# A change to a kernel

A Trainium2 kernel in Tile for eight cores. Each change is traced through the code before it is run; then its result is given, and at the end why.

## The kernel

This version passes the check below. Lines that stand in the diff are not repeated here, as marked.

~~~python
import numpy as np
import concourse.bass as bass
import concourse.tile as tile
from concourse import mybir
from concourse.libnrt import (
    PhysicalAddress,
# ... lines 7 to 12 stand in the diff
OP = mybir.AluOpType
ENG = mybir.EngineType
AX = mybir.AxisListType
N = 1024
C = 256
NQ = 256
P = 128
XW = 260
XO = 2
SCALE = 1.0 / 16.0
def input_shard_spec():
    return {"x": ("core_a", None, None, None)}
def _peer(arm, rank):
    phys = logical_to_physical_core_id(
        arm.logical - arm.logical % 8 + rank, arm.node_id_4, trn_type="TRN2"
    )
    pa = PhysicalAddress.from_phys(phys)
    return pa, get_dma_mask_from_physical(arm.pa.phys, phys)
def kernel(tc: tile.TileContext, ins: dict, outs: list) -> None:
    nc = tc.nc
    x = ins["x"].rearrange("b h w c -> (b h w) c")
    out = outs[0].rearrange("b h w c -> (b h w) c")
    W = [
        {k: ins[f"L0_conv_{k}"] for k in ("gamma", "beta", "bq", "bv", "bp", "wq", "wk", "wv", "wp")},
        {
            "gamma": ins["L1_conv_gn_gamma"], "beta": ins["L1_conv_gn_beta"],
            "bq": ins["L1_conv_bq"], "bv": ins["L1_conv_bv"], "bp": ins["L1_conv_bo"],
            "wq": ins["L1_conv_wq"], "wk": ins["L1_conv_wk"], "wv": ins["L1_conv_wv"],
            "wp": ins["L1_conv_wo"],
        },
# ... lines 43 to 117 stand in the diff
            for h in range(2):
# ... lines 119 to 379 stand in the diff
~~~

## The check

Each version is built for the chip and then run in the instruction-level simulator with its race detector on. The run must end, and the outputs must be finite and agree with the reference within bounds. A version can fail by a data race, a semaphore race, a deadlock, NaN or inf, wrong values, a read of memory that it has not written, or a refusal by the build. The simulator fills memory that was never written with NaN and refuses most reads of bytes that still belong to an earlier tile. Tile gives a tile its slot at its first write; tiles of one tag take their slots in the order in which the code first writes them, while other ready work may be reordered; a deadlock over slots is found when the kernel is built.

## Change 1, to the kernel above

~~~diff
--- before.py
+++ after.py
@@ -7,6 +7,7 @@
     get_dma_mask_from_physical,
     logical_to_physical_core_id,
 )
+from concourse.masks import make_identity
 BF = mybir.dt.bfloat16
 F32 = mybir.dt.float32
 ACTF = mybir.ActivationFunctionType
@@ -43,75 +44,85 @@
     ]
     EPS = [1e-5, 1e-6]
     VEC = ("gamma", "beta", "bq", "bv", "bp")
-    gmat = np.kron(np.eye(16), np.full((8, 8), 0.125)).astype(np.float32)
-    cst_np = np.concatenate([np.eye(P, dtype=np.float32), gmat], axis=1)
-    cst_d = nc.inline_tensor(cst_np, name="cst")
+    GA, BE, BQ, BV, BP = range(5)
+    gm_np = np.kron(np.eye(16), np.full((8, 8), 1.0 / (8 * N))).astype(np.float32)
+    gm_d = nc.inline_tensor(gm_np, name="gm")
     with (
         tc.sbuf_pool(name="sb", bufs=1) as sb,
-        tc.psum_pool(name="ps", bufs=4) as ps,
+        tc.psum_pool(name="ps", bufs=8) as ps,
+        tc.manual_schedule(),
     ):
-        def pt(name, shape=(P, 1024), dtype=F32):
+        def pt(name, shape, dtype=F32):
             return ps.tile(list(shape), dtype, name=name, tag="b")
+        def mm(o, l, r, start, stop, skip=False):
+            nc.tensor.matmul(o, l, r, start=start, stop=stop, skip_group_check=skip)
         xs = sb.tile([P, 8, XW], BF, name="xs")
+        xr = x.rearrange("(j p) c -> p j c", p=P)
+        w = [{k: sb.tile([P, 2, C], BF, name=f"{k}{L}") for k in ("wq", "wk", "wv", "wp")} for L in range(2)]
+        vrow = [sb.tile([5, C], BF, name=f"vrow{L}") for L in range(2)]
+        ident = sb.tile([P, P], BF, name="ident")
+        identf = sb.tile([P, P], F32, name="identf")
+        gm = sb.tile([P, P], F32, name="gm_sb")
+        ones = sb.tile([P, 512], BF, name="ones")
+        onesf = sb.tile([P, P], F32, name="onesf")
+        half = sb.tile([P, 2], F32, name="half")
+        def loadw(eng, L, k):
+            eng.dma_start(out=w[L][k][:], in_=W[L][k].rearrange("(h p) d -> p h d", p=P))
+        def loadx(q):
+            nc.sync.dma_start(out=xs[:, 2 * q:2 * q + 2, XO:XO + C], in_=xr[:, 2 * q:2 * q + 2, :])
+        nc.vector.memset(ident[:], 0.0)
+        nc.vector.memset(ones[:], 1.0)
         nc.vector.memset(xs[:, :, 1:2], 1.0)
         nc.vector.memset(xs[:, :, XO + C:XO + C + 1], 1.0)
-        xr = x.rearrange("(j p) c -> p j c", p=P)
-        w = [{}, {}]
-        for L in range(2):
-            for k in ("wq", "wk", "wv", "wp"):
-                w[L][k] = sb.tile([P, 2, C], BF, name=f"{k}{L}")
-        def loadw(eng, L, k):
-            eng.dma_start(out=w[L][k][:], in_=W[L][k].rearrange("(h p) d -> p h d", p=P))
-        cst = sb.tile([P, 2 * P], F32, name="cst_sb")
-        nc.gpsimd.dma_start(out=cst[:], in_=cst_d[:, :])
-        for q in range(4):
-            nc.sync.dma_start(out=xs[:, 2 * q:2 * q + 2, XO:XO + C], in_=xr[:, 2 * q:2 * q + 2, :])
-        loadw(nc.scalar, 0, "wk")
-        loadw(nc.scalar, 0, "wq")
-        vrow = [sb.tile([5, C], BF, name=f"vrow{L}") for L in range(2)]
-        for i, k in enumerate(VEC):
-            nc.gpsimd.dma_start(out=vrow[0][i:i + 1, :], in_=W[0][k][None, :])
-        loadw(nc.sync, 0, "wv")
-        loadw(nc.sync, 0, "wp")
-        for i, k in enumerate(VEC):
-            nc.gpsimd.dma_start(out=vrow[1][i:i + 1, :], in_=W[1][k][None, :])
+        nc.vector.memset(onesf[:], 1.0)
+        nc.vector.memset(half[:, 0:2], -0.5)
+        nc.scalar.preload_act_table_set("natural_log_exp_and_others")
+        loadx(0)
+        loadx(1)
+        loadx(2)
+        loadw(nc.sync, 0, "wk")
+        loadx(3)
+        for k in ("wq", "wv", "wp"):
+            loadw(nc.sync, 0, k)
         for k in ("wk", "wq", "wv", "wp"):
             loadw(nc.sync, 1, k)
-        gm = cst[:, P:2 * P]
-        identf = cst[:, 0:P]
-        ident = sb.tile([P, P], BF, name="ident")
-        nc.vector.tensor_copy(ident[:], identf)
-        ones = sb.tile([P, P], BF, name="ones")
-        nc.vector.memset(ones[:], 1.0)
-        onesf = sb.tile([P, P], F32, name="onesf")
-        nc.vector.memset(onesf[:], 1.0)
-        epsc = sb.tile([P, 2], F32, name="epsc")
-        nc.vector.memset(epsc[:, 0:1], EPS[0])
-        nc.vector.memset(epsc[:, 1:2], EPS[1])
-        nc.scalar.preload_act_table_set("natural_log_exp_and_others")
+        for i, k in enumerate(VEC):
+            nc.sync.dma_start(out=vrow[1][i:i + 1, :], in_=W[1][k][None, :])
+        make_identity(nc, ident[:], nomemset=True)
+        for i, k in enumerate(VEC):
+            if i == 3:
+                nc.gpsimd.dma_start(out=gm[:], in_=gm_d[:, :])
+            nc.gpsimd.dma_start(out=vrow[0][i:i + 1, :], in_=W[0][k][None, :])
+        nc.vector.tensor_copy(identf[:], ident[:])
         offv = (nc.vector.partition_id() % 4) * NQ
-        gpid = nc.gpsimd.partition_id() % 4
-        kT = [sb.tile([P, 2, NQ], BF, name=f"kT{k}") for k in range(4)]
+        kT = [sb.tile([P, 2, 2, P], BF, name=f"kT{k}") for k in range(4)]
         kX = [sb.tile([P, 2, C], BF, name=f"kX{k}") for k in range(4)]
-        kS = [sb.tile([P, 12], F32, name=f"kS{k}") for k in range(4)]
-        gat = [sb.tile([P, 2, C], BF, name=f"gat{r}") for r in range(8)]
-        def transpose(dst, src, name):
-            nc.tensor.transpose(dst, src, ident[:])
+        sall = sb.tile([P, 9, 4], F32, name="sall")
+        nc.vector.memset(sall[:, 8, 0:2], 0.0)
+        nc.vector.memset(sall[:, 8, 2:4], EPS[1] * N)
+        gat = sb.tile([P, 8, 2, C], BF, name="gat")
+        own = sb.tile([P, 2, C], BF, name="own")
+        wkT = [None, None]
+        wqT = [None, None]
+        wvT = [None, None]
         wqk = [sb.tile([P, 2, C], BF, name=f"wqk{L}") for L in range(2)]
         wvp = [sb.tile([P, 2, C], BF, name=f"wvp{L}") for L in range(2)]
+        wvpa = [sb.tile([P, 2, C], BF, name=f"wvpa{L}") for L in range(2)]
         rq = [sb.tile([P, 2], F32, name=f"rq{L}") for L in range(2)]
         vcol = [sb.tile([P, 2, 5], F32, name=f"vcol{L}") for L in range(2)]
         vcolb = [sb.tile([P, 2, 5], BF, name=f"vcolb{L}") for L in range(2)]
+        def evac(eng, dst, src):
+            if eng is nc.scalar:
+                nc.scalar.copy(dst, src)
+            else:
+                eng.tensor_copy(dst, src)
         def wtrans(L, k, eng):
             t = sb.tile([P, 2, C], BF, name=f"{k}T{L}")
             p = pt(f"p{k}T{L}", (P, 2, C), BF)
             for dh in range(2):
                 for ch in range(2):
-                    transpose(p[:, dh, ch * P:(ch + 1) * P], w[L][k][:, ch, dh * P:(dh + 1) * P], "w")
-            if eng is nc.scalar:
-                nc.scalar.copy(t[:], p[:])
-            else:
-                nc.vector.tensor_copy(t[:], p[:])
+                    nc.tensor.transpose(p[:, dh, ch * P:(ch + 1) * P], w[L][k][:, ch, dh * P:(dh + 1) * P], ident[:])
+            evac(eng, t[:], p[:])
             return t
         def vecs(L):
             p = pt(f"pv{L}", (P, 2, 6), BF)
@@ -119,261 +130,330 @@
                 nc.tensor.transpose(p[:, h, 0:5], vrow[L][:, h * P:(h + 1) * P], ident[0:5, 0:5])
             nc.vector.tensor_copy(vcol[L][:], p[:, :, 0:5])
             nc.vector.tensor_copy(vcolb[L][:], p[:, :, 0:5])
-        def wprep_qk(L):
-            wkT = wtrans(L, "wk", nc.scalar)
-            wqT = wtrans(L, "wq", nc.scalar)
-            p = pt(f"pwqk{L}", (P, 2, C))
+        def wprod(dst, lT, r, name, engs):
+            p = [pt(f"{name}{ch}", (P, C)) for ch in range(2)]
             for ch in range(2):
                 for dh in range(2):
-                    nc.tensor.matmul(p[:, ch, :], wqT[:, dh, ch * P:(ch + 1) * P], wkT[:, dh, :],
-                                     start=dh == 0, stop=dh == 1)
-            nc.scalar.copy(wqk[L][:], p[:])
+                    mm(p[ch][:], lT[:, dh, ch * P:(ch + 1) * P], r[:, dh, :], dh == 0, dh == 1)
+                evac(engs[ch], dst[:, ch, :], p[ch][:])
+        def qbias(L):
             pr = pt(f"prq{L}", (P, 2))
             for ch in range(2):
                 for dh in range(2):
-                    nc.tensor.matmul(pr[:, ch:ch + 1], wkT[:, dh, ch * P:(ch + 1) * P],
-                                     vcolb[L][:, dh, 2:3], start=dh == 0, stop=dh == 1)
+                    mm(pr[:, ch:ch + 1], wkT[L][:, dh, ch * P:(ch + 1) * P], vcolb[L][:, dh, BQ:BQ + 1], dh == 0, False)
+                for h in range(2):
+                    mm(pr[:, ch:ch + 1], wqk[L][:, h, ch * P:(ch + 1) * P], vcolb[L][:, h, BE:BE + 1], False, h == 1)
             nc.vector.tensor_copy(rq[L][:], pr[:])
-        def wprep_vp(L):
-            wvT = wtrans(L, "wv", nc.scalar)
-            p = pt(f"pwvp{L}", (P, 2, C))
-            for ch in range(2):
-                for dh in range(2):
-                    nc.tensor.matmul(p[:, ch, :], wvT[:, dh, ch * P:(ch + 1) * P], w[L]["wp"][:, dh, :],
-                                     start=dh == 0, stop=dh == 1)
-            nc.scalar.copy(wvp[L][:], p[:])
-        def affine(L, st):
-            pg = pt(f"pg{L}", (P, 2, 2))
-            nc.tensor.matmul(pg[:], gm, st[:], start=True, stop=True)
-            m2 = sb.tile([P, 2], F32, name=f"m2{L}")
-            nc.scalar.activation(m2[:], pg[:, :, 0], ACTF.Square)
-            var = sb.tile([P, 2], F32, name=f"var{L}")
-            nc.vector.tensor_tensor(out=var[:], in0=pg[:, :, 1], in1=m2[:], op=OP.subtract)
-            lnv = sb.tile([P, 2], F32, name=f"lnv{L}")
-            nc.scalar.activation(lnv[:], var[:], ACTF.Ln, bias=epsc[:, L:L + 1])
+        def affine(L, pgs):
+            nv = sb.tile([P, 2], F32, name=f"nv{L}")
             rstd = sb.tile([P, 2], F32, name=f"rstd{L}")
-            nc.scalar.activation(rstd[:], lnv[:], ACTF.Exp, scale=-0.5)
             a = sb.tile([P, 2], F32, name=f"a{L}")
-            nc.vector.tensor_mul(a[:], rstd[:], vcol[L][:, :, 0])
+            for h in range(2):
+                nc.vector.scalar_tensor_tensor(out=nv[:, h:h + 1], in0=pgs[:, h:h + 1], scalar=pgs[:, h:h + 1],
+                                               in1=pgs[:, 2 + h:3 + h], op0=OP.mult, op1=OP.subtract, reverse1=True)
+            nc.gpsimd.tensor_tensor(out=rstd[:], in0=nv[:], in1=half[:, 0:2], op=OP.pow)
+            nc.vector.tensor_mul(a[:], rstd[:], vcol[L][:, :, GA])
+            return a
+        def affine2(L, pgs, a):
+            rqa = sb.tile([P, 2], F32, name=f"rqa{L}")
             ma = sb.tile([P, 2], F32, name=f"ma{L}")
-            nc.vector.tensor_tensor(out=ma[:], in0=pg[:, :, 0], in1=a[:], op=OP.mult)
-            b = sb.tile([P, 2], F32, name=f"b{L}")
-            nc.vector.tensor_sub(b[:], vcol[L][:, :, 1], ma[:])
-            return a, b
-        def consts(L, b, want_col):
             bb = sb.tile([P, 2], BF, name=f"bb{L}")
-            nc.gpsimd.tensor_copy(bb[:], b[:])
-            bc = sb.tile([P, 3, 2, P], BF, name=f"bc{L}")
-            for h in range(2):
-                nc.gpsimd.tensor_scalar(out=bc[:, 0, h, :], in0=onesf[:], scalar1=b[:, h:h + 1],
+            nc.gpsimd.tensor_tensor(out=rqa[:], in0=rq[L][:], in1=a[:], op=OP.mult)
+            nc.gpsimd.tensor_tensor(out=ma[:], in0=pgs[:, 0:2], in1=a[:], op=OP.mult)
+            nc.gpsimd.tensor_tensor(out=bb[:], in0=vcol[L][:, :, BE], in1=ma[:], op=OP.subtract)
+            return rqa, bb
+        def scale_vp(L, a):
+            for h in range(2):
+                nc.gpsimd.tensor_scalar(out=wvpa[L][:, h, :], in0=wvp[L][:, h, :], scalar1=a[:, h:h + 1],
                                         scalar2=None, op0=OP.mult)
-                nc.gpsimd.tensor_scalar(out=bc[:, 1, h, :], in0=onesf[:], scalar1=vcol[L][:, h, 3:4],
-                                        scalar2=None, op0=OP.mult)
-                nc.gpsimd.tensor_scalar(out=bc[:, 2, h, :], in0=onesf[:], scalar1=vcol[L][:, h, 4:5],
-                                        scalar2=None, op0=OP.mult)
+        def row_const(L, bb):
             pr = pt(f"pcr{L}", (P, C))
             for h in range(2):
-                nc.tensor.matmul(pr[:], bc[:, 0, h, :], wvp[L][:, h, :], start=h == 0, stop=False)
-            for h in range(2):
-                nc.tensor.matmul(pr[:, h * P:(h + 1) * P], bc[:, 2, h, :], ident[:], start=False, stop=False,
-                                 skip_group_check=True)
-            for h in range(2):
-                nc.tensor.matmul(pr[:], bc[:, 1, h, :], w[L]["wp"][:, h, :], start=False, stop=h == 1)
-            cr = sb.tile([P, C], F32, name=f"cr{L}")
-            nc.scalar.copy(cr[:], pr[:])
-            if not want_col:
-                return cr, None
+                mm(pr[:], bb[:, h:h + 1].to_broadcast([P, P]), wvp[L][:, h, :], h == 0, False)
+            for h in range(2):
+                mm(pr[:, h * P:(h + 1) * P], vcolb[L][:, h, BP:BP + 1].to_broadcast([P, P]), ident[:], False, False, True)
+            for h in range(2):
+                mm(pr[:], vcolb[L][:, h, BV:BV + 1].to_broadcast([P, P]), w[L]["wp"][:, h, :], False, h == 1)
+            return pr
+        def col_const(L, bb):
             pc = pt(f"pcc{L}", (P, 2))
             for eh in range(2):
-                for h in range(2):
-                    nc.tensor.matmul(pc[:, eh:eh + 1], wvp[L][:, h, eh * P:(eh + 1) * P], bb[:, h:h + 1],
-                                     start=h == 0, stop=False)
-                for h in range(2):
-                    nc.tensor.matmul(pc[:, eh:eh + 1], w[L]["wp"][:, h, eh * P:(eh + 1) * P],
-                                     vcolb[L][:, h, 3:4], start=False, stop=h == 1)
-            cc_ = sb.tile([P, 2], F32, name=f"cc{L}")
-            nc.vector.tensor_tensor(out=cc_[:], in0=pc[:], in1=vcol[L][:, :, 4], op=OP.add)
-            return cr, cc_
-        def attention(L, a, b, xm, keysT, vals, s_chunks):
+                e = slice(eh * P, (eh + 1) * P)
+                for h in range(2):
+                    mm(pc[:, eh:eh + 1], wvp[L][:, h, e], bb[:, h:h + 1], h == 0, False)
+                for h in range(2):
+                    mm(pc[:, eh:eh + 1], w[L]["wp"][:, h, e], vcolb[L][:, h, BV:BV + 1], False, h == 1)
+            c = sb.tile([P, 2], F32, name=f"cc{L}")
+            nc.vector.tensor_tensor(out=c[:], in0=pc[:], in1=vcol[L][:, :, BP], op=OP.add)
+            return c
+        def queries(L, a, pgs, xm):
             xn = sb.tile([P, 2, NQ], BF, name=f"xn{L}")
-            for h in range(2):
-                nc.vector.tensor_scalar(out=xn[:, h, :], in0=xm(h), scalar1=a[:, h:h + 1],
-                                        scalar2=b[:, h:h + 1], op0=OP.mult, op1=OP.add)
             pq = pt(f"pq{L}", (P, 2, NQ))
+            for h in range(2):
+                nc.vector.tensor_scalar(out=xn[:, h, :], in0=xm(h), scalar1=pgs[:, h:h + 1],
+                                        scalar2=a[:, h:h + 1], op0=OP.subtract, op1=OP.mult)
+                for eh in range(2):
+                    mm(pq[:, eh, :], wqk[L][:, h, eh * P:(eh + 1) * P], xn[:, h, :],
+                       h == 0 and eh == 0, h == 1, True)
+            return pq
+        def queries2(L, a, rqa, pq):
             qT = sb.tile([P, 2, NQ], BF, name=f"qT{L}")
-            for eh in range(2):
-                for h in range(2):
-                    nc.tensor.matmul(pq[:, eh, :], wqk[L][:, h, eh * P:(eh + 1) * P], xn[:, h, :],
-                                     start=h == 0, stop=h == 1)
-                nc.vector.tensor_scalar(out=qT[:, eh, :], in0=pq[:, eh, :], scalar1=rq[L][:, eh:eh + 1],
-                                        scalar2=a[:, eh:eh + 1], op0=OP.add, op1=OP.mult)
-            zT = sb.tile([P, 2, NQ], BF, name=f"zT{L}")
-            S, ST, diag = [], [], []
-            for qt in range(2):
+            nc.vector.tensor_scalar(out=qT[:, 0, :], in0=pq[:, 0, :], scalar1=rq[L][:, 0:1],
+                                    scalar2=a[:, 0:1], op0=OP.add, op1=OP.mult)
+            nc.scalar.activation(qT[:, 1, :], pq[:, 1, :], ACTF.Identity, bias=rqa[:, 1:2], scale=a[:, 1:2])
+            return qT
+        class Att:
+            def __init__(s, L, qT, chunks, vals):
+                s.L, s.qT, s.chunks, s.vals = L, qT, chunks, vals
+                s.S, s.PT, s.l, s.nb, s.Pm, s.po = {}, {}, {}, {}, {}, {}
+                for qt in range(2):
+                    s.Pm[qt] = sb.tile([P, 8, P], BF, name=f"P{L}{qt}")
+                    s.PT[qt] = sb.tile([P, 8, P], BF, name=f"PT{L}{qt}")
+                    s.l[qt] = sb.tile([P, 2], F32, name=f"l{L}{qt}")
+                    s.nb[qt] = sb.tile([P, 4], F32, name=f"nb{L}{qt}")
+            def score(s, qt):
                 q = slice(qt * P, (qt + 1) * P)
-                s = pt(f"S{L}{qt}")
-                for (c0, cw, rhs) in s_chunks:
+                for g in range(2):
+                    t = pt(f"S{s.L}{qt}{g}", (P, 512))
+                    s.S[qt, g] = t
+                    first = True
                     for h in range(2):
-                        nc.tensor.matmul(s[:, c0:c0 + cw], qT[:, h, q], rhs(h), start=h == 0, stop=h == 1)
-                m = sb.tile([P, 1], F32, name=f"m{L}{qt}")
-                nc.vector.reduce_max(m[:], s[:], axis=AX.X)
-                dg = sb.tile([P, P], BF, name=f"dg{L}{qt}")
-                nc.vector.tensor_scalar(out=dg[:], in0=ident[:], scalar1=m[:], scalar2=-1.0,
-                                        op0=OP.mult, op1=OP.mult)
-                diag.append(dg)
-            for qt in range(2):
-                q = slice(qt * P, (qt + 1) * P)
-                st = pt(f"ST{L}{qt}", (P, 8, P))
-                for kt in range(8):
+                        for (c0, cw, rhs) in s.chunks[g]:
+                            mm(t[:, c0:c0 + cw], s.qT[:, h, q], rhs(h), first, h == 1, True)
+                            first = False
+            def rowmax(s, qt):
+                nb = s.nb[qt]
+                for g in range(2):
+                    nc.vector.reduce_max(nb[:, g:g + 1], s.S[qt, g][:], axis=AX.X)
+                nc.vector.tensor_scalar(out=nb[:, 2:3], in0=nb[:, 0:1], scalar1=nb[:, 1:2], scalar2=-SCALE,
+                                        op0=OP.max, op1=OP.mult)
+            def exp(s, qt):
+                for g in range(2):
+                    nc.scalar.activation(s.Pm[qt][:, 4 * g:4 * g + 4, :], s.S[qt, g][:].rearrange("p (k n) -> p k n", n=P),
+                                         ACTF.Exp, bias=s.nb[qt][:, 2:3], scale=SCALE, accum_out=s.l[qt][:, g:g + 1])
+            def trans(s, qt, g, eng):
+                if g == 0:
+                    s.pPT = pt(f"pPT{s.L}{qt}", (P, 8, P), BF)
+                k = slice(4 * g, 4 * g + 4)
+                for kt in range(4 * g, 4 * g + 4):
+                    nc.tensor.transpose(s.pPT[:, kt, :], s.Pm[qt][:, kt, :], ident[:])
+                evac(eng, s.PT[qt][:, k, :], s.pPT[:, k, :])
+            def pv(s, qt, g):
+                if g == 0:
+                    s.po[qt] = pt(f"po{s.L}{qt}", (P, 2, P))
+                for kt in range(4 * g, 4 * g + 4):
                     for h in range(2):
-                        nc.tensor.matmul(st[:, kt, :], keysT(h, kt), qT[:, h, q],
-                                         start=(kt % 4 == 0 and h == 0), stop=False, skip_group_check=True)
-                ST.append(st)
-            for qt in range(2):
-                q = slice(qt * P, (qt + 1) * P)
-                st = ST[qt]
-                for g in range(2):
-                    nc.tensor.matmul(st[:, 4 * g:4 * g + 4, :], ones[:],
-                                     diag[qt][:, None, :].to_broadcast([P, 4, P]),
-                                     start=False, stop=True, skip_group_check=True)
-                pT = sb.tile([P, 8, P], BF, name=f"pT{L}{qt}")
-                nc.scalar.activation(pT[:], st[:], ACTF.Exp, scale=SCALE)
-                po = pt(f"po{L}{qt}")
-                for kt in range(8):
-                    nc.tensor.matmul(po[:, 512:640], ones[:], pT[:, kt, :], start=kt == 0, stop=kt == 7)
-                for h in range(2):
-                    for kt in range(8):
-                        nc.tensor.matmul(po[:, h * P:(h + 1) * P], vals(kt, h), pT[:, kt, :],
-                                         start=kt == 0, stop=kt == 7)
-                rl = sb.tile([P, P], F32, name=f"rl{L}{qt}")
-                nc.vector.reciprocal(rl[:], po[:, 512:640])
-                for h in range(2):
-                    nc.vector.scalar_tensor_tensor(out=zT[:, h, q], in0=po[:, h * P:(h + 1) * P],
-                                                   scalar=a[:, h:h + 1], in1=rl[:], op0=OP.mult, op1=OP.mult)
-            return zT
+                        mm(s.po[qt][:, h, :], s.vals(kt, h), s.PT[qt][:, kt, :], kt == 0 and h == 0, kt == 7, True)
+            def recip(s, qt):
+                rl = sb.tile([P, 1], F32, name=f"rl{s.L}{qt}")
+                ls = sb.tile([P, 1], F32, name=f"ls{s.L}{qt}")
+                nc.vector.tensor_tensor(out=ls[:], in0=s.l[qt][:, 0:1], in1=s.l[qt][:, 1:2], op=OP.add)
+                nc.vector.reciprocal(rl[:], ls[:])
+                return rl
+        for i in range(4):
+            pw = pt(f"warm{i}", (P, 512))
+            mm(pw[:], ones[:, 0:P], ones[:], True, True)
+        xT = sb.tile([P, 2, N], BF, name="xT")
+        pG = pt("pG", (P, 2, C))
+        pGf = pG[:].rearrange("p h c -> p (h c)")
+        for q in range(4):
+            p = pt(f"pxT{q}", (P, 2, C), BF)
+            for jj in range(2):
+                j = 2 * q + jj
+                for h in range(2):
+                    nc.tensor.transpose(p[:, h, jj * P:(jj + 1) * P], xs[:, j, XO + h * P:XO + (h + 1) * P], ident[:])
+                for h in range(2):
+                    r0 = 1 if h == 0 else XO + P
+                    mm(pG[:, h, 0:P + 1], xs[:, j, XO + h * P:XO + (h + 1) * P], xs[:, j, r0:r0 + P + 1],
+                       j == 0 and h == 0, j == 7, True)
+            evac(nc.vector if q % 2 == 0 else nc.scalar, xT[:, :, q * C:(q + 1) * C], p[:])
+        st0 = sb.tile([P, 4], F32, name="st0")
+        junk = sb.tile([P, P], F32, name="junk")
+        nc.vector.tensor_copy(st0[:, 0:2], pGf[:, 0:C + P + 1:C + P])
+        for h in range(2):
+            d0 = 1 if h == 0 else 0
+            nc.vector.tensor_tensor_reduce(out=junk[:], in0=pG[:, h, d0:d0 + P], in1=identf[:], scale=1.0,
+                                           scalar=EPS[0] * N, op0=OP.mult, op1=OP.add, accum_out=st0[:, 2 + h:3 + h])
+        wkT[0] = wtrans(0, "wk", nc.scalar)
+        pg0 = pt("pg0", (P, 4))
+        mm(pg0[:], gm[:], st0[:], True, True)
+        wqT[0] = wtrans(0, "wq", nc.scalar)
+        vecs(0)
+        pgs0 = sb.tile([P, 4], F32, name="pgs0")
+        nc.vector.tensor_copy(pgs0[:], pg0[:])
+        a0 = affine(0, pgs0)
+        wprod(wqk[0], wqT[0], wkT[0], "pwqk0", (nc.scalar, nc.vector))
+        qbias(0)
         groups = [list(range(8))]
-        shared = [t[:] for t in kT[1:] + kX[1:] + kS[1:] + gat[1:]]
-        with tc.collective(replica_groups=groups, shared_outs=shared, sems=16) as cc:
-            sT, sX, sS, sG = cc.sems[0:3], cc.sems[3:6], cc.sems[6:9], cc.sems[9:16]
-            def exchange(tiles, sems):
-                for arm in tc.SwitchCoreId([ENG.Pool], n=128):
-                    rank = arm.logical % 8
-                    tr, taken = [], 0
-                    for k in range(1, 4):
-                        pa, mask = _peer(arm, rank ^ k)
-                        free = [e for e in range(16) if (mask & ~taken) >> e & 1][:5]
-                        assert len(free) == 5
-                        m = sum(1 << e for e in free)
-                        taken |= m
-                        tr.append(bass.RemoteDMATransfer(
-                            dma_engine_mask=m, src=tiles[0][:],
-                            dst=bass.Dst(tiles[k][:], rid=pa.rid, pnc=pa.pnc, write_sem=sems[k - 1].sem)))
-                    cc.remote_dma_fused(tr)
-                for k in range(1, 4):
-                    cc.wait_inc(sems[k - 1], 5, acquire=[tiles[k][:]])
-            xT = sb.tile([P, 2, N], BF, name="xT")
-            pG = [pt(f"pG{h}", (P, P + 1)) for h in range(2)]
-            for g in range(2):
-                p = pt(f"pxT{g}", (P, 2, 512), BF)
-                for jj in range(4):
-                    j = 4 * g + jj
+        shared = [t[:] for t in kT[1:] + kX[1:]] + [sall[:], gat[:]]
+        with tc.collective(replica_groups=groups, shared_outs=shared, sems=7) as cc:
+            sA0, sA1, sB, sX, sG0, sG1, sL = cc.sems
+            gpid = nc.gpsimd.partition_id() % 4
+            xoT = sb.tile([P, 2, NQ], BF, name="xoT")
+            xo = sb.tile([P, 2, C], BF, name="xo")
+            nc.gpsimd.tensor_copy(xoT[:], xT[:, :, bass.ds(gpid * NQ, NQ)])
+            pq0 = queries(0, a0, pgs0, lambda h: xT[:, h, bass.ds(offv, NQ)])
+            wvT[0] = wtrans(0, "wv", nc.scalar)
+            rqa0, bb0 = affine2(0, pgs0, a0)
+            qT0 = queries2(0, a0, rqa0, pq0)
+            A = Att(0, qT0,
+                    [[(0, 512, (lambda h, g=g: xT[:, h, g * 512:(g + 1) * 512]))] for g in range(2)],
+                    lambda kt, h: xs[:, kt, XO + h * P:XO + (h + 1) * P])
+            A.score(0)
+            wprod(wvp[0], wvT[0], w[0]["wp"], "pwvp0", (nc.scalar, nc.scalar))
+            scale_vp(0, a0)
+            A.score(1)
+            A.rowmax(0)
+            pcr0 = row_const(0, bb0)
+            cc0 = col_const(0, bb0)
+            A.exp(0)
+            A.rowmax(1)
+            def rl_bcast(qt):
+                rl = A.recip(qt)
+                dg = sb.tile([P, P], F32, name=f"dg{qt}")
+                nc.gpsimd.tensor_scalar(out=dg[:], in0=identf[:], scalar1=rl[:], scalar2=None, op0=OP.mult)
+                prl = pt(f"prl{qt}", (P, P))
+                mm(prl[:], onesf[:], dg[:], True, True)
+                rlb = sb.tile([P, P], F32, name=f"rlb{qt}")
+                nc.scalar.copy(rlb[:], prl[:])
+                return rlb
+            zT0 = sb.tile([P, 2, 2, P], BF, name="zT0")
+            r0 = sb.tile([P, 2, C], F32, name="r0")
+            cr0 = sb.tile([P, C], F32, name="cr0")
+            sq = sb.tile([P, P], BF, name="sq")
+            pxt = [None, None]
+            px1 = [None, None]
+            def z0(qt, rlb):
+                nc.vector.tensor_tensor(out=zT0[:, qt, :, :], in0=A.po[qt][:],
+                                        in1=rlb[:, None, :].to_broadcast([P, 2, P]), op=OP.mult)
+            def keys(qt):
+                pxt[qt] = pt(f"pxt{qt}", (P, 2, P))
+                for eh in range(2):
+                    mm(pxt[qt][:, eh, :], ident[:], xoT[:, eh, qt * P:(qt + 1) * P], eh == 0, False, True)
+                for eh in range(2):
                     for h in range(2):
-                        transpose(p[:, h, jj * P:(jj + 1) * P], xs[:, j, XO + h * P:XO + (h + 1) * P], "x")
-                    for h in range(2):
-                        r0 = 1 if h == 0 else XO + P
-                        nc.tensor.matmul(pG[h][:], xs[:, j, XO + h * P:XO + (h + 1) * P],
-                                         xs[:, j, r0:r0 + P + 1], start=j == 0, stop=j == 7)
-                nc.scalar.copy(xT[:, 0, g * 512:(g + 1) * 512], p[:, 0, :])
-                nc.vector.tensor_copy(xT[:, 1, g * 512:(g + 1) * 512], p[:, 1, :])
-            vecs(0)
-            st0 = sb.tile([P, 2, 2], F32, name="st0")
-            junk = sb.tile([P, P], F32, name="junk")
-            for h in range(2):
-                d0 = 1 if h == 0 else 0
-                s0 = 0 if h == 0 else P
-                nc.vector.tensor_tensor_reduce(out=junk[:], in0=pG[h][:, d0:d0 + P], in1=identf, scale=1.0 / N,
-                                               scalar=0.0, op0=OP.mult, op1=OP.add, accum_out=st0[:, h, 1:2])
-                nc.vector.tensor_scalar(out=st0[:, h, 0:1], in0=pG[h][:, s0:s0 + 1], scalar1=1.0 / N,
-                                        scalar2=None, op0=OP.mult)
-            wprep_qk(0)
-            a0, b0 = affine(0, st0)
-            wprep_vp(0)
-            cr0, cc0 = consts(0, b0, True)
-            r0 = sb.tile([P, 2, C], F32, name="r0")
-            rT0 = sb.tile([P, 2, NQ], F32, name="rT0")
+                        mm(pxt[qt][:, eh, :], wvpa[0][:, h, eh * P:(eh + 1) * P], zT0[:, qt, h, :], False, h == 1, True)
+                for eh in range(2):
+                    nc.vector.tensor_scalar(out=kT[0][:, qt, eh, :], in0=pxt[qt][:, eh, :], scalar1=cc0[:, eh:eh + 1],
+                                            scalar2=0.0, op0=OP.add, op1=OP.add, accum_out=sall[:, qt, eh:eh + 1])
+                    nc.scalar.activation(sq[:], pxt[qt][:, eh, :], ACTF.Square, bias=cc0[:, eh:eh + 1],
+                                         accum_out=sall[:, qt, 2 + eh:3 + eh])
+            def values(qt):
+                px1[qt] = pt(f"px1{qt}", (P, C))
+                for h in range(2):
+                    mm(px1[qt][:], zT0[:, qt, h, :], wvpa[0][:, h, :], h == 0, h == 1)
+                nc.vector.tensor_tensor(out=kX[0][:, qt, :], in0=px1[qt][:], in1=r0[:, qt, :], op=OP.add)
+            A.trans(0, 0, nc.vector)
+            A.trans(0, 1, nc.vector)
+            rlb0 = rl_bcast(0)
+            A.pv(0, 0)
+            A.exp(1)
+            A.trans(1, 0, nc.vector)
+            A.pv(0, 1)
+            z0(0, rlb0)
+            A.trans(1, 1, nc.scalar)
+            nc.scalar.copy(cr0[:], pcr0[:])
+            rlb1 = rl_bcast(1)
+            keys(0)
+            A.pv(1, 0)
+            A.pv(1, 1)
+            z0(1, rlb1)
+            keys(1)
             for t in range(2):
-                nc.gpsimd.tensor_tensor(out=r0[:, t, :], in0=xs[:, bass.ds(gpid * 2 + t, 1), XO:XO + C].squeeze(1)
-                                        if hasattr(xs[:, 0, :], "squeeze") else xs[:, bass.ds(gpid * 2 + t, 1), XO:XO + C],
+                nc.gpsimd.tensor_tensor(out=r0[:, t, :], in0=xs[:, bass.ds(gpid * 2 + t, 1), XO:XO + C].rearrange("p o c -> p (o c)"),
                                         in1=cr0[:], op=OP.add)
-            for h in range(2):
-                nc.gpsimd.tensor_scalar(out=rT0[:, h, :], in0=xT[:, h, bass.ds(gpid * NQ, NQ)],
-                                        scalar1=cc0[:, h:h + 1], scalar2=None, op0=OP.add)
-            zT0 = attention(
-                0, a0, b0,
-                lambda h: xT[:, h, bass.ds(offv, NQ)],
-                lambda h, kt: xT[:, h, kt * P:(kt + 1) * P],
-                lambda kt, h: xs[:, kt, XO + h * P:XO + (h + 1) * P],
-                [(c * 512, 512, (lambda h, c=c: xT[:, h, c * 512:(c + 1) * 512])) for c in range(2)],
-            )
-            pxt = pt("px1T", (P, 2, NQ))
-            for eh in range(2):
-                for h in range(2):
-                    nc.tensor.matmul(pxt[:, eh, :], wvp[0][:, h, eh * P:(eh + 1) * P], zT0[:, h, :],
-                                     start=h == 0, stop=h == 1)
-                nc.vector.tensor_tensor(out=kT[0][:, eh, :], in0=pxt[:, eh, :], in1=rT0[:, eh, :], op=OP.add)
-                nc.vector.bn_stats(out=kS[0][:, eh * 6:eh * 6 + 6], in_=kT[0][:, eh, :])
-            exchange(kT, sT)
-            exchange(kS, sS)
-            px1 = pt("px1", (P, 2, C))
-            for t in range(2):
-                for h in range(2):
-                    nc.tensor.matmul(px1[:, t, :], zT0[:, h, t * P:(t + 1) * P], wvp[0][:, h, :],
-                                     start=h == 0, stop=h == 1)
-                nc.vector.tensor_tensor(out=kX[0][:, t, :], in0=px1[:, t, :], in1=r0[:, t, :], op=OP.add)
-            exchange(kX, sX)
+            values(0)
+            values(1)
+            def split(arm, rank, per):
+                taken, res = 0, []
+                for k, n in per:
+                    pa, mask = _peer(arm, rank ^ k)
+                    free = [e for e in range(16) if (mask & ~taken) >> e & 1][:n]
+                    assert len(free) == n
+                    m = sum(1 << e for e in free)
+                    taken |= m
+                    res.append((k, pa, m))
+                return res
+            def xfer(m, src, dst, pa, sem):
+                return bass.RemoteDMATransfer(dma_engine_mask=m, src=src,
+                                              dst=bass.Dst(dst, rid=pa.rid, pnc=pa.pnc, write_sem=sem.sem))
+            for arm in tc.SwitchCoreId([ENG.Pool], n=128):
+                rank = arm.logical % 8
+                for qt in range(2):
+                    per = split(arm, rank, [(1, 4), (2, 4), (3, 4), (1, 1), (2, 1), (3, 1)])
+                    cc.remote_dma_fused(
+                        [xfer(m, kT[0][:, qt, :, :], kT[k][:, qt, :, :], pa, (sA0, sA1)[qt]) for k, pa, m in per[:3]]
+                        + [xfer(m, sall[:, qt, :], sall[:, 2 * k + qt, :], pa, sB) for k, pa, m in per[3:]],
+                        local_sem=sL)
+                per = split(arm, rank, [(1, 5), (2, 5), (3, 5)])
+                cc.remote_dma_fused([xfer(m, kX[0][:], kX[k][:], pa, sX) for k, pa, m in per], local_sem=sL)
+            cc.wait_inc(sA0, 12, acquire=[kT[k][:, 0, :, :] for k in range(1, 4)])
+            cc.wait_inc(sA1, 12, acquire=[kT[k][:, 1, :, :] for k in range(1, 4)])
+            cc.wait_inc(sB, 6, acquire=[sall[:, 2:8, :]])
+            cc.wait_inc(sX, 15, acquire=[kX[k][:] for k in range(1, 4)])
             vecs(1)
-            wprep_qk(1)
-            wprep_vp(1)
-            sall = sb.tile([P, 2, 4, 6], F32, name="sall")
-            mv = sb.tile([P, 2, 2], F32, name="mv")
-            st1 = sb.tile([P, 2, 2], F32, name="st1")
-            for k in range(4):
-                nc.gpsimd.tensor_copy(sall[:, :, k, :], kS[k][:].rearrange("p (h s) -> p h s", h=2))
-            for h in range(2):
-                nc.vector.bn_aggr(out=mv[:, h, :], in_=sall[:, h, :, :])
-            sq = sb.tile([P, 2], F32, name="sq")
-            nc.vector.tensor_mul(sq[:], mv[:, :, 0], mv[:, :, 0])
-            nc.vector.tensor_copy(st1[:, :, 0], mv[:, :, 0])
-            nc.vector.tensor_add(st1[:, :, 1], mv[:, :, 1], sq[:])
-            a1, b1 = affine(1, st1)
-            cr1, _ = consts(1, b1, False)
+            wkT[1] = wtrans(1, "wk", nc.scalar)
+            wqT[1] = wtrans(1, "wq", nc.vector)
+            wprod(wqk[1], wqT[1], wkT[1], "pwqk1", (nc.scalar, nc.vector))
+            qbias(1)
+            pg1 = pt("pg1", (P, 9, 4))
+            mm(pg1[:], gm[:], sall[:], True, True)
+            pgs1 = sb.tile([P, 4], F32, name="pgs1")
+            nc.vector.reduce_sum(pgs1[:], pg1[:].rearrange("p k s -> p s k"), axis=AX.X)
+            a1 = affine(1, pgs1)
+            pq1 = queries(1, a1, pgs1, lambda h: kT[0][:, :, h, :])
+            wvT[1] = wtrans(1, "wv", nc.scalar)
+            rqa1, bb1 = affine2(1, pgs1, a1)
+            qT1 = queries2(1, a1, rqa1, pq1)
+            A = Att(1, qT1,
+                    [[(i * NQ, NQ, (lambda h, k=2 * g + i: kT[k][:, :, h, :])) for i in range(2)] for g in range(2)],
+                    lambda kt, h: kX[kt // 2][:, kt % 2, h * P:(h + 1) * P])
+            A.score(0)
+            wprod(wvp[1], wvT[1], w[1]["wp"], "pwvp1", (nc.scalar, nc.scalar))
+            scale_vp(1, a1)
+            A.score(1)
+            A.rowmax(0)
+            pcr1 = row_const(1, bb1)
+            A.exp(0)
+            A.rowmax(1)
+            cr1 = sb.tile([P, C], F32, name="cr1")
             r1 = sb.tile([P, 2, C], F32, name="r1")
+            zT1 = sb.tile([P, 2, 2, P], BF, name="zT1")
+            rl = [None, None]
+            def fin(qt):
+                nc.vector.tensor_copy(zT1[:, qt, :, :], A.po[qt][:])
+                p = pt(f"px2{qt}", (P, C))
+                for h in range(2):
+                    mm(p[:], zT1[:, qt, h, :], wvpa[1][:, h, :], h == 0, h == 1)
+                nc.vector.scalar_tensor_tensor(out=own[:, qt, :], in0=p[:], scalar=rl[qt][:], in1=r1[:, qt, :],
+                                               op0=OP.mult, op1=OP.add)
+            A.trans(0, 0, nc.vector)
+            A.trans(0, 1, nc.vector)
+            rl[0] = A.recip(0)
+            A.pv(0, 0)
+            nc.scalar.copy(cr1[:], pcr1[:])
             for t in range(2):
                 nc.gpsimd.tensor_tensor(out=r1[:, t, :], in0=kX[0][:, t, :], in1=cr1[:], op=OP.add)
-            zT1 = attention(
-                1, a1, b1,
-                lambda h: kT[0][:, h, :],
-                lambda h, kt: kT[kt // 2][:, h, (kt % 2) * P:(kt % 2 + 1) * P],
-                lambda kt, h: kX[kt // 2][:, kt % 2, h * P:(h + 1) * P],
-                [(k * NQ, NQ, (lambda h, k=k: kT[k][:, h, :])) for k in range(4)],
-            )
-            px2 = pt("px2", (P, 2, C))
-            for t in range(2):
-                for h in range(2):
-                    nc.tensor.matmul(px2[:, t, :], zT1[:, h, t * P:(t + 1) * P], wvp[1][:, h, :],
-                                     start=h == 0, stop=h == 1)
-                nc.vector.tensor_tensor(out=gat[0][:, t, :], in0=px2[:, t, :], in1=r1[:, t, :], op=OP.add)
-            outr = out.rearrange("(r t p) e -> r p t e", r=8, p=P)
+            A.exp(1)
+            A.trans(1, 0, nc.vector)
+            A.pv(0, 1)
+            fin(0)
+            A.trans(1, 1, nc.scalar)
+            rl[1] = A.recip(1)
+            A.pv(1, 0)
+            A.pv(1, 1)
+            fin(1)
+            cc.wait_inc(sL, 45, acquire_for_writing=[kT[0][:], kX[0][:], sall[:]], block_collective=True)
+            outr = out.rearrange("(r t p) e -> p t r e", r=8, p=P)
             for arm in tc.SwitchCoreId([ENG.Pool, ENG.SP], n=128):
                 rank = arm.logical % 8
                 if rank == 0:
-                    nc.sync.dma_start(out=outr[0], in_=gat[0][:])
-                    for r in range(1, 8):
-                        cc.wait_inc(sG[r - 1], 8, acquire=[gat[r][:]])
-                        nc.sync.dma_start(out=outr[r], in_=gat[r][:])
+                    tot = sum(bin(_peer(arm, r)[1]).count("1") for r in range(1, 8))
+                    for qt in range(2):
+                        nc.sync.dma_start(out=outr[:, qt, 0, :], in_=own[:, qt, :])
+                        cc.wait_inc((sG0, sG1)[qt], tot, acquire=[gat[:, 1:8, qt, :]])
+                        nc.sync.dma_start(out=outr[:, qt, 1:8, :], in_=gat[:, 1:8, qt, :])
                 else:
                     pa, mask = _peer(arm, 0)
-                    eng = [e for e in range(16) if mask >> e & 1][:8]
-                    cc.remote_dma_fused([bass.RemoteDMATransfer(
-                        dma_engine_mask=sum(1 << e for e in eng), src=gat[0][:],
-                        dst=bass.Dst(gat[rank][:], rid=pa.rid, pnc=pa.pnc, write_sem=sG[rank - 1].sem))])
+                    for qt in range(2):
+                        cc.remote_dma_fused([xfer(mask, own[:, qt, :], gat[:, rank, qt, :], pa, (sG0, sG1)[qt])])
~~~

### Trace

1. Hunks in order.
- Import: `make_identity`.
- Setup: constant `gm` scaled 1/(8N); the PSUM pool goes from 4 to 8 buffers of tag "b"; `tc.manual_schedule()` is added; loads move mostly to `nc.sync`; new tiles `half`, `sall` [P,9,4], `gat` [P,8,2,C], `own`, and `kT` becomes [P,2,2,P].
- Weights and affine: `wprod`, `qbias`, `affine` with `pow`, broadcast stationary operands.
- Attention: class `Att`, with exp by rows, PE transposes and a row-sum accumulator.
- Layer 0 front moves ahead of the collective; `pG` becomes one tile.
- Collective: 7 semaphores, fused sends with `local_sem=sL`, statistics in `sall`.
- Output: `own` plus gathered `gat` in two halves.

2. PSUM sizes. `(P, 512)` F32, `(P, 2, C)` F32 and `(P, 8, P)` BF are each 2048 bytes per partition, one bank. Eight buffers make 16 KiB, exactly PSUM. No matmul output exceeds 512 fp32. This closes.

3. Do slots deadlock with fixed order? Start: warm0-3, `pG`, pxT0-2 fill eight; pxT3 takes a slot whose warm matmul is over. The `pG` readers precede `pg0`. Middle: S00, S01, pwvp00, pwvp01, S10, S11, pcr0, pcc0 are eight. Next is pPT00, written after `A.exp(0)`, which released S00. prl0 follows S01; po0 and pPT01 follow the pwvp copies; prl1 and pxt0 come after `A.exp(1)`; po1 comes after `nc.scalar.copy(cr0[:], pcr0[:])`. Every freeing reader stands earlier in the code than the write needing its slot. Layer 1 has the same order, with `cr1` copied before po1. No cycle.

4. Do shared banks lose partial sums? `mm(pG[:, h, 0:P + 1], ..., j == 0 and h == 0, j == 7, True)`: at j=0,h=0 bits clear; at j=0,h=1 the flag is off and the bits of columns 256..384 are clear, so it overwrites; j=1..7 add. The Trainium skill (PSUM) gives this idiom for groups on disjoint columns. `queries`, `score`, `pv` and `keys` each start only on the bank's first matmul. `qbias` and `col_const` start a second column only after the first is complete, and cleared bits leave data intact. No loss.

5. Statistics. Column 1 of `xs` is one, so pG[:,0,0] is the sum for half 0; column XO+C=258 is one, so pG[:,1,128] is the sum for half 1. Flat slice 0:385:384 gives indices 0 and 384, correct. The diagonal starts at 1 for h=0 and 0 for h=1, matching `d0`. The seed is EPS·N per channel; eight channels over 8N give eps. `reverse1=True` makes nv = in1 − mean², then power −0.5 from `half`. The pow runs on GpSimd with SBUF operands only.

6. Query algebra. `xn=(x-mean)*a` omits beta; `qbias` adds `wqk` times beta to `rq`, which restores it. `qT=(pq+rq)*a` on VectorE equals `a*pq + rqa` on ScalarE. Key shifts are constant along a softmax row and drop out. Values use raw x with `wvpa = wvp*a`; `bb=beta-mean*a` enters `row_const` and `col_const`. The algebra closes.

7. Unwritten reads? `ident` is zeroed by VectorE before `make_identity(..., nomemset=True)`; `identf` is copied after that. `ones` is filled to 512 columns before the warm matmuls. `vrow`, `gm` and all `w` have DMAs. `nb` column 3 and `xo` are never read. `pv` transposes write five of six slots; the copy reads 0:5, and the odd sixth slot is padding, which suits the pairwise PE write. `sall` row 8 is memset, rows 0..1 come from the accumulators, rows 2..7 from peers. The `pg1` matmul reads all 36 values per partition, and all are present.

8. Key order. Layer 0 score column g·512+n belongs to xs tile 4g+n//128. In layer 1, g=1,i=1 is core k=3, columns 256..511 with qt 0 then 1, so kt=6,7, and `kX[kt // 2][:, kt % 2]` gives kX[3] tiles 0 and 1. Matches. `s.pPT` is replaced at (1,0), after (0,1) was evacuated.

9. Is the normalisation right? The first layer's `onesf` times diag(rl) puts rl[q] in every partition, and `z0` multiplies `po[c,h,q]` by it. In layer 1, `rl[qt][:]` is per partition q of `px2`, the right axis. Both `recip` calls follow their `exp`.

10. Operand legality. DVE inputs: `z0` has one PSUM input and one SBUF input; `values` likewise. GpSimd's `affine2`, `scale_vp`, `dg`, `r0`, `r1` read SBUF only. Is `kT[0][:, :, h, :]` ([P,2,128]) against `xn[:, h, :]` ([P,256]) refused? Counts agree at 256 per partition and the partition is dim 0 alone; the Trainium skill states no rule that both patterns have one shape, so a residual build risk stays. The moving operand in layer 1 `score` has the same form. `vrow[1]` moves from GpSimd to `nc.sync`: an HWDGE queue cannot cast (the Trainium skill, DMA). Input dtypes are not printed; x and the weights already travelled over `nc.sync` and `nc.scalar` into BF tiles uncast, so bf16 for the vectors is likely, not proved.

11. Send counts. Per qt: 4+4+4 engines for kT and 1+1+1 for `sall`, 15 disjoint engines. A receiver gets 12 on sA0, 12 on sA1, 6 on sB and 15 on sX; the waits are 12, 12, 6, 15. Local: 15+15+15 = 45, which `cc.wait_inc(sL, 45, ...)` matches. Each wait needs the full total on its semaphore, so no partial set of increments meets it.

12. Does a remote write hit a local one? Peer rank^k writes row 2k+qt with k=1..3, rows 2..7; its inverse is the same k, so three senders use distinct rows. Local accumulators write rows 0..1. `shared` names all of `sall[:]`, wider than needed; bytes stay disjoint, and the row 8 memset precedes the collective. Acquires cover 2:8 before `pg1`. Whether the builder objects to local writes in the shared tile is not shown.

13. Final gather. Rank 0 waits `tot`, the sum of mask bits from rank 0 to r, while a sender raises by the mask from r to 0. Equality requires symmetric bit counts; the mask function is not printed. Rows: r·256+t·128+p, matching `outr[:, qt, 1:8, :]` with [P,7,C]. `own` has no later writer, so its outgoing reads meet no overwrite.

14. Cross-engine waits. PE waits for `dg` on GpSimd, whose queue before it holds `scale_vp`, fed by earlier PE and ScalarE work. The Pool send block waits on `values` and `keys`, earlier in the code. In the exchange each core sends before it waits for its peers' data. No circular wait.

15. Weighing: no certain fault was found. The riskiest access is the peers' write into `sall` beside local statistics, closed by `acquire=[sall[:, 2:8, :]]` and the count of 6. Remaining doubts are mask symmetry, the dtype of `vrow[1]` and builder rules on differing shapes; the build would be the first place to object. The forecast is a pass.

Verdict before the run: it passes the check (chance of passing: 71 in 100).

### Result

The version passed the check.

## Why change 1 passed

A near version read memory that it had not written, or went out of bounds:

~~~text
concourse.bass_interp.WorkerFailure: Worker process crashed during simulation: 1 (exit code 1), 2 (exit code 1), 3 (exit code 1), 4 (exit code 1), 5 (exit code 1), 6 (exit code 1), 7 (exit code 1), 8 (exit code 1)
Worker 1 raised RuntimeError: Attempt to read data for sbuf tensor wvp0_170 (id: 36) accessed memory that's uninitialized
(The other workers' errors are in this exception's `raised`, and on stderr.)
~~~

From that version to this one:

~~~diff
--- before.py
+++ after.py
@@ -162,8 +162,9 @@
             nc.gpsimd.tensor_tensor(out=ma[:], in0=pgs[:, 0:2], in1=a[:], op=OP.mult)
             nc.gpsimd.tensor_tensor(out=bb[:], in0=vcol[L][:, :, BE], in1=ma[:], op=OP.subtract)
+            return rqa, bb
+        def scale_vp(L, a):
             for h in range(2):
                 nc.gpsimd.tensor_scalar(out=wvpa[L][:, h, :], in0=wvp[L][:, h, :], scalar1=a[:, h:h + 1],
                                         scalar2=None, op0=OP.mult)
-            return rqa, bb
         def row_const(L, bb):
             pr = pt(f"pcr{L}", (P, C))
@@ -301,4 +302,5 @@
             A.score(0)
             wprod(wvp[0], wvT[0], w[0]["wp"], "pwvp0", (nc.scalar, nc.scalar))
+            scale_vp(0, a0)
             A.score(1)
             A.rowmax(0)
@@ -409,4 +411,5 @@
             A.score(0)
             wprod(wvp[1], wvT[1], w[1]["wp"], "pwvp1", (nc.scalar, nc.scalar))
+            scale_vp(1, a1)
             A.score(1)
             A.rowmax(0)
~~~

The easiest place to break is the new `wvpa` product. `scale_vp` reads `wvp[L]`, which has one writer, the `evac` copies in `wprod(wvp[0], wvT[0], w[0]["wp"], "pwvp0", (nc.scalar, nc.scalar))`.

The near version kept that multiply inside `affine2`. The call `rqa0, bb0 = affine2(0, pgs0, a0)` stands before the `wprod` line, so GpSimd read `wvp[0]` before any instruction had written it. The message names `wvp0_170` and "uninitialized", which fits that read; it prints no instruction, but every other reader of `wvp[0]` (`row_const`, `col_const`) is called after `wprod`, and the differing lines move nothing but this multiply.

Tile orders a read behind the writes traced before it; a later write gives that read no producer. That rule follows from Tile's access tracking; the code supplies the order and the message the refusal.

Here `scale_vp(0, a0)` follows `wprod`, so the multiply waits for both ScalarE copies, and `keys` and `values` then read a filled `wvpa[0]`. `scale_vp(1, a1)` has the same place in layer 1. That the near version would have failed there too is not run.

The exchange is also sound: 12, 12, 6 and 15 arrive against equal waits, with 45 locally. The simulator's pass settles nothing about the chip.

The trace in hindsight. The forecast was right, but the deciding risk was hardly tested. Step 7, on unwritten reads, omits `wvp` and `wvpa`; only step 14 touches the order, calling `scale_vp` "fed by earlier PE and ScalarE work". Step 15 names `sall` as the riskiest access instead.

Step 3 is false in "Layer 1 has the same order": layer 1 has no `pcc`, `prl` or `pxt` tile. S00 to `pcr1` make seven, so the eighth tile back from its first `pPT` is the `pwvT1` one. The no-cycle finding still stands.

The result settles, for the build and simulator, the differing operand shapes and the `vrow[1]` loads on sync (step 10), the `sall` declaration (step 12), and the `tot` count (step 13), which rested on the unprinted mask function.

To carry over. When a helper that reads a precomputed tile is split or moved, find that tile's only writer and check that every call of the helper comes after it in the code.
